# A change to a kernel

A Trainium2 kernel in raw Bass. Each change is traced through the code before it is run; then its result is given, and at the end why.

## The kernel

This version passes the check below. Parts that the changes do not touch are left out, as marked.

~~~python
from contextlib import ExitStack
import concourse.bass as bass
from concourse import mybir
F32 = mybir.dt.float32
F32R = mybir.dt.float32r
ALU = mybir.AluOpType
ACT = mybir.ActivationFunctionType
AX_X = mybir.AxisListType.X
P = 128
LAYERS = 2
HEADS = 8
BANK = 512
GROUPS = 32
# ... lines 14 to 20 stand in the diff
    between, after = [None] * SLOTS, [None] * SLOTS
    for u in range(SLOTS):
        if u % 4 == 3:
            between[u] = ("pv", 0, u // 4)
        if u % 4 == 0:
            between[u] = ("pv", 1, (u // 4 - 1) % 4)
    after[0], between[1] = ("vt", 0), ("vt", 1)
# ... lines 28 to 51 stand in the diff
    PAIRS = HEADS // 2
    D = C // HEADS
    SCALE = float(D) ** -0.5
    HALF = T // 2
    NC8 = T // P
    TURNS = LAYERS * IMAGES
    assert D == 64 and KC == 4 and PAIRS == 4 and HALF == BANK and NC8 * 2 == SLOTS
    with ExitStack() as ctx:
        def sb(name, shape, dt=F32):
# ... lines 61 to 72 stand in the diff
        klo = sb("k_lo", [P, 2, 2, T], F32R)
        vt = sb("v_channels", [P, T])
        vst = sb("v_pixels", [P, NC8, 4, D], F32R)
        probs = [sb(f"probs{i}", [P, T]) for i in range(4)]
        pt = [sb(f"probs_t{n}", [P, 2, NC8, 256], F32R) for n in ("hi", "lo")]
        o_half = sb("o_half", [P, 256])
        o_sum = sb("o_sum", [P, BANK])
        o_hi = sb("o_hi", [P, BANK], F32R)
# ... lines 81 to 83 left out
        bias = sb("bias", [P, LAYERS * PAIRS, 3])
        gnw = sb("gnw", [P, LAYERS, KC])
        gnb = sb("gnb", [P, LAYERS, KC])
# ... lines 87 to 93 stand in the diff
        cvar = sb("cvar", [P, KC])
        rstd = sb("rstd", [P, KC])
        power = sb("power", [P, KC])
        coef_a0 = sb("coef_a0", [P, KC])
        coef_a = sb("coef_a", [P, KC])
        coef_b = sb("coef_b", [P, KC])
# ... lines 100 to 102 left out
        ps_s = [ctx.enter_context(nc.psum_tensor(f"ps_scores{i}", [P, T], F32)) for i in range(2)]
        ps_t = ctx.enter_context(nc.psum_tensor("ps_transposed", [P, T], F32))
        ps_m = [ctx.enter_context(nc.psum_tensor(f"ps_small{i}", [P, BANK], F32)) for i in range(2)]
# ... lines 106 to 114 left out
        small_free = [sem(f"small_free{i}") for i in range(2)]
        to_act = sem("to_act")
        to_dve = sem("to_dve")
        hi_out = sem("hi_out")
        q_out = sem("q_out")
# ... lines 120 to 137 stand in the diff
        moments_ready = sem("moments_ready")
        var_ready = sem("var_ready")
        rstd_ready = sem("rstd_ready")
        coef_ready = sem("coef_ready")
        xn_ready = sem("xn_ready")
        x_hi = sem("x_hi")
        x_split = sem("x_split")
# ... lines 145 to 184 stand in the diff
                    for part in (HI, LO):
                        sp.dma_start(qst[part * D:part * D + D, par, h, :].bitcast(F32), nat[h * D:h * D + D, part, :].bitcast(F32)).then_inc(q_stacked, 16)
            def stack_k(par):
                sp.wait_ge(k_out, 1).then_inc(k_out, -1)
                for h in range(2):
# ... lines 190 to 244 stand in the diff
                h, qb = head_of(u), u // 2
                for half in range(2):
                    cols = slice(half * HALF, (half + 1) * HALF)
                    for n, k in enumerate((khi, klo)):
                        last = nc.tensor.matmul(ps_s[u % 2][:, cols], qst[:, par, h, qb * P:(qb + 1) * P], k[:, par, h, cols], start=n == 0, stop=n == 1)
                last.then_inc(scores_ready, 1)
            def transposes(u):
                pe.wait_ge(probs_ready, 1).then_inc(probs_ready, -1)
                for s in range(2):
                    pe.wait_ge(t_lo, 1).then_inc(t_lo, -1)
                    for c in range(4 * s, 4 * s + 4):
                        last = nc.tensor.transpose(ps_t[:, c * P:(c + 1) * P], probs[u % 4][:, c * P:(c + 1) * P], ident[:])
                    last.then_inc(t_ready, 1)
            def attend(key, h):
                out = start_small(key)
                for c in range(NC8):
                    for part in (HI, LO):
                        last = nc.tensor.matmul(out[:, 0:256], vst[:, c, 2 * h:2 * h + 2, :].rearrange("p a d -> p (a d)"), pt[part][:, h, c, :],
                                                start=c == 0 and part == HI, stop=c == NC8 - 1 and part == LO)
                last.then_inc(to_act, 1)
            def turn_v(key, half):
                out = start_small(key)
                for c in range(4):
                    last = nc.tensor.transpose(out[:, c * P:(c + 1) * P], vt[:, (4 * half + c) * P:(4 * half + c + 1) * P], ident[:])
                last.then_inc(to_act, 1)
# ... lines 270 to 276 stand in the diff
                out = start_small(key)
                nc.tensor.matmul(out[:, 0:2 * KC], averager[:], moments[:].rearrange("p c s -> p (c s)"), start=True, stop=True).then_inc(to_dve, 1)
            def group_var(key):
                pe.wait_ge(moments_ready, 1).then_inc(moments_ready, -1)
                out = start_small(key)
                nc.tensor.matmul(out[:, 0:KC], averager[:], cvar[:], start=True, stop=True).then_inc(to_dve, 1)
            def read_out(key):
                pe.wait_ge(small_free[bank[key]], 1)
            def run(key):
                kind = key[1]
                if kind == "pv":
                    attend(key, key[2])
                elif kind == "vt":
# ... lines 290 to 316 stand in the diff
            with pe.Fori(0, TURNS):
                for p in range(PAIRS):
# ... lines 319 to 325 stand in the diff
                            read_out((p, "k", 1))
                            pe.sem_inc(k_out, 1)
# ... lines 328 to 337 stand in the diff
                        if u + 3 == SLOTS:
                            pe.wait_ge(k_stacked, 128).then_inc(k_stacked, -128)
                        scores((u + 3) % SLOTS, par if u + 3 < SLOTS else 1 - par)
# ... lines 341 to 344 left out
            read_out((0, "pv", 1, 3))
            pe.sem_inc(o_out, 1)
            for c in range(KC):
# ... lines 348 to 354 stand in the diff
                act.wait_ge(max_ready, 1).then_inc(max_ready, -1)
                nc.scalar.activation(probs[u % 4][:], ps_s[u % 2][:], ACT.Exp, bias=neg_max[:, u % 2:u % 2 + 1],
                                     accum_out=row_sum[:, u % 2:u % 2 + 1]).then_inc(exp_done, 1)
# ... lines 358 to 369 stand in the diff
                h, q = head_of(u), u // 2 % 2 * P
                for s in range(2):
                    act.wait_ge(t_ready, 1).then_inc(t_ready, -1)
                    nc.scalar.activation(pt[HI][:, h, 4 * s:4 * s + 4, q:q + P], ps_t[:, s * BANK:(s + 1) * BANK].rearrange("p (c q) -> p c q", q=P), ACT.Copy).then_inc(t_hi, 1)
            def run(p, item, bias_of):
# ... lines 375 to 385 left out
                elif kind == "v":
                    add_bias_v(p, where[0], bias_of(2))
            def add_bias_v(p, half, bias_ap):
# ... lines 389 to 416 stand in the diff
                layer = i // IMAGES
                layer_next = (i + 1) // IMAGES % LAYERS
                layer_last = (i + TURNS - 1) // IMAGES % LAYERS
                for p in range(PAIRS):
                    pair = layer * PAIRS + p + 1 if p < 3 else layer_next * PAIRS
                    def bias_of(j):
                        return bias[:, bass.ds(pair, 1), j:j + 1].rearrange("p o j -> p (o j)")
                    after_last = None
                    for u, (between, after) in enumerate(zip(*schedule(p))):
# ... lines 426 to 443 stand in the diff
        def _(dve):
            def own(instruction):
                instruction.then_inc(dve_own, 1)
                dve.wait_ge(dve_own, 1).then_inc(dve_own, -1)
# ... lines 448 to 450 left out
            def inverse(u):
                dve.wait_ge(exp_done, 1).then_inc(exp_done, -1)
                dve.sem_inc(scores_free, 1)
                nc.vector.reciprocal(row_inv[:, u % 4:u % 4 + 1], row_sum[:, u % 2:u % 2 + 1]).then_inc(inv_ready, 1)
            def rest_qk(p, name, half, bias_ap):
# ... lines 456 to 458 left out
                nc.vector.scalar_tensor_tensor(out=nat[:, LO, cols], in0=ps_m[n][:], scalar=bias_ap, in1=nat[:, HI, cols].bitcast(F32),
                                               op0=ALU.add, op1=ALU.subtract).then_inc(small_free[n], 1)
            def sum_halves(p, h, qt):
# ... lines 462 to 464 left out
                nc.vector.tensor_tensor(o_sum[rows, (qt % 2) * 256:(qt % 2 + 1) * 256], ps_m[n][rows, 0:256], o_half[rows, :], ALU.add).then_inc(small_free[n], 1)
            def add_projection(p, half, c):
                dve.wait_ge(to_dve, 1).then_inc(to_dve, -1)
                n = bank[(p, "proj", half, c)]
                cols = slice(half * HALF, (half + 1) * HALF)
# ... lines 470 to 510 stand in the diff
                nc.vector.tensor_tensor(vst[:, 4 * half:4 * half + 4, 1:3, :], ps_m[n][:].rearrange("p (c h d) -> p c h d", c=4, h=2),
                                        vst[:, 4 * half:4 * half + 4, 0:4:3, :].bitcast(F32), ALU.subtract).then_inc(small_free[n], 1)
            def rest_t(u):
                h, q = head_of(u), u // 2 % 2 * P
                for s in range(2):
                    dve.wait_ge(t_hi, 1).then_inc(t_hi, -1)
                    nc.vector.tensor_tensor(pt[LO][:, h, 4 * s:4 * s + 4, q:q + P], ps_t[:, s * BANK:(s + 1) * BANK].rearrange("p (c q) -> p c q", q=P),
                                            pt[HI][:, h, 4 * s:4 * s + 4, q:q + P].bitcast(F32), ALU.subtract).then_inc(t_lo, 1)
            def run(p, item, bias_of):
# ... lines 520 to 522 left out
                if kind == "pv":
                    sum_halves(p, *where)
                elif kind == "vt":
                    rest_v(p, where[0])
# ... lines 527 to 543 stand in the diff
            nc.vector.memset(gate[:, 1, 0:1], 0.0)
            nc.vector.memset(gate[:, 1, 1:2], 1.0)
            nc.vector.memset(gnw[:, 1, :], 0.0)
# ... lines 547 to 551 left out
            own(nc.vector.tensor_scalar(obias[:, 0, :], obias[:, 0, :], oscale[:, 0:1], None, ALU.mult))
            for n in range(2):
# ... lines 554 to 582 stand in the diff
                for p in range(PAIRS):
                    pair = layer * PAIRS + p + 1 if p < 3 else layer_next * PAIRS
                    def bias_of(j):
# ... lines 586 to 606 stand in the diff
        @block.gpsimd
        def _(pool):
            def own(instruction):
                instruction.then_inc(pool_own, 1)
                pool.wait_ge(pool_own, 1).then_inc(pool_own, -1)
# ... lines 612 to 626 stand in the diff
            own(nc.gpsimd.memset(ident[:], 0.0))
            nc.gpsimd.affine_select(out=ident[:], in_=ident[:], compare_op=ALU.not_equal, fill=1.0, base=0,
                                    pattern=[[-1, P]], channel_multiplier=1).then_inc(const_ready, 1)
            per_group = C // GROUPS
            own(nc.gpsimd.memset(averager[:], 1.0 / per_group))
            by_group = averager[:].rearrange("p (g m) -> p g m", m=per_group)
            own(nc.gpsimd.affine_select(out=by_group, in_=by_group, compare_op=ALU.is_ge, fill=0.0, base=0,
# ... lines 634 to 656 stand in the diff
    import concourse.bacc as bacc
    from concourse.bass_utils import run_bass_kernel_spmd
    B, C, H, W = x.shape
# ... lines 660 to 673 left out
        "pb": np.stack([lay_channels(L0_conv_proj_b), lay_channels(L1_conv_b_proj)]),
    }
# ... lines 676 to 682 stand in the diff
~~~

## The check

Each version is built for the chip and then run in the instruction-level simulator with its race detector on. The run must end, and the outputs must be finite and agree with the reference within bounds. A version can fail by a data race, a semaphore race, a deadlock, NaN or inf, wrong values, a read of memory that it has not written, or a refusal by the build. The simulator fills memory that was never written with NaN and refuses most reads of bytes that still belong to an earlier tile. The race detector takes semaphore waits and drains, with what follows from them, as order. Queue order serves between TensorE's matmuls and transposes, except in the row-tile case below; on another engine it does not order a compute instruction's write after an earlier compute instruction's read, whatever the distance. It also counts as data races, when nothing orders them, two engines on one PSUM bank and 32-partition quadrant, reads included; two matmuls from different row tiles of one tiling mode into one bank and quadrant; and two Pool instructions in which different Q7 cores both read or both write the same 16 partitions, the cores being counted from each operand's start partition. A wait on an engine's compute instruction covers its earlier compute instructions. Most reads of SBUF or PSUM bytes last written under another tensor's name are refused, padding included.

## Change 1, to the kernel above

~~~diff
--- before.py
+++ after.py
@@ -14,7 +14,16 @@
 EPS = 1e-6
 HI, LO = 0, 1
 SLOTS = 16
+STATS_PAIR = 1
+MEAN_SLOT, VAR_SLOT = 9, 15
 NORM_PAIR = 2
+NORM_SLOT = 6
+X_SLOTS = [(2, 10, 0, 0), (2, 11, 0, 1), (2, 12, 0, 2), (2, 14, 0, 3),
+           (2, 15, 1, 0), (3, 0, 1, 1), (3, 3, 1, 2), (3, 4, 1, 3)]
+K_OUT_SLOT = 11
+O_OUT_SLOTS = (1, 9)
+ACC_OUT_SLOT = 4
+SPLIT_W = {"v": (3, 4), "o": (6, 7), "q": (10, 11), "k": (14, 15)}
 def head_of(u):
     return u % 2
 def schedule(p):
@@ -28,24 +37,16 @@
     for c in range(4):
         after[2 + c] = ("proj", 1, c)
         after[11 + c] = ("proj", 0, c)
-    if p < 3:
-        places = {2: ("q", 0), 5: ("q", 1), 6: ("v", 0), 9: ("k", 0), 10: ("k", 1), 14: ("v", 1)}
-    else:
-        places = {5: ("q", 0), 6: ("q", 1), 9: ("k", 0), 10: ("k", 1), 13: ("v", 0), 14: ("v", 1)}
-    for u, item in places.items():
+    for u, item in {2: ("q", 0), 5: ("q", 1), 6: ("v", 0), 9: ("k", 0), 10: ("k", 1), 14: ("v", 1)}.items():
         between[u] = item
-    if p == NORM_PAIR:
-        after[9], after[10] = ("mean",), ("var",)
+    if p == STATS_PAIR:
+        after[MEAN_SLOT], after[VAR_SLOT] = ("mean",), ("var",)
     return between, after
 def group_banks():
     order = [(p, *item) for p in range(4) for pair in zip(*schedule(p)) for item in pair if item]
     assert len(order) % 2 == 0
     return {key: n % 2 for n, key in enumerate(order)}
-def q_out_slot(p):
-    return 1 + schedule(p)[0].index(("q", 1))
-K_OUT_SLOT = 11
-O_OUT_SLOTS = (1, 9)
-ACC_OUT_SLOT = 6
+Q_OUT_SLOT = 1 + schedule(0)[0].index(("q", 1))
 def build(nc, x, w, b, gn, pb, y):
     IMAGES, C, T = x.shape
     KC = C // P
@@ -61,12 +62,11 @@
             return ctx.enter_context(nc.sbuf_tensor(name, shape, dt))
         def sem(name):
             return ctx.enter_context(nc.semaphore(name))
-        split_w = nc.dram_tensor("split_w", (LAYERS * PAIRS, P, 4, 2, 512), F32, kind="Internal").ap()
         xs = sb("xs", [P, 2, KC, T], F32R)
         raw = sb("raw", [P, KC, T])
         acc = sb("acc", [P, KC, T])
-        wt = [sb(f"w_{n}", [P, 2, KC, P], F32R) for n in "qkv"]
-        wp = sb("w_proj", [P, 2, KC, P], F32R)
+        wt = {n: sb(f"w_{n}", [P, 2, KC, P], F32R) for n in "qkvo"}
+        stage = sb("w_stage", [P, KC, P])
         nat = sb("nat", [P, 2, T], F32R)
         qst = sb("q_stack", [P, 2, 2, T], F32R)
         khi = sb("k_hi", [P, 2, 2, T], F32R)
@@ -87,7 +87,6 @@
         gate = sb("gate", [P, LAYERS, 2])
         oscale = sb("oscale", [P, LAYERS])
         obias = sb("obias", [P, LAYERS, KC])
-        zero = sb("zero", [P, 1])
         stats = sb("stats", [P, KC, 2, 6])
         moments = sb("moments", [P, KC, 2])
         gmean = sb("gmean", [P, KC])
@@ -120,18 +119,21 @@
         k_out = sem("k_out")
         q_stacked = sem("q_stacked")
         k_stacked = sem("k_stacked")
-        w_used = sem("w_used")
-        w_ready = [sem(f"w_ready_{n}") for n in "qkv"]
-        wp_used = sem("wp_used")
-        wp_ready = sem("wp_ready")
+        w_first = [sem(f"w_first{i}") for i in range(3)]
+        stage_ready = sem("stage_ready")
+        stage_used = sem("stage_used")
+        wq_hi = sem("wq_hi")
+        wq_lo = sem("wq_lo")
+        w_hi = sem("w_hi")
+        w_ready = {n: sem(f"w_ready_{n}") for n in "qkvo"}
         o_out = sem("o_out")
+        o_hi_done = sem("o_hi_done")
         o_split = sem("o_split")
-        o_hi_done = sem("o_hi_done")
-        acc_ready = sem("acc_ready")
+        acc_ready = [sem(f"acc_ready{c}") for c in range(KC)]
         acc_done = sem("acc_done")
         out_ready = sem("out_ready")
-        stored = sem("stored")
-        copied = sem("copied")
+        stored = [sem(f"stored{c}") for c in range(KC)]
+        raw_first = [sem(f"raw_first{c}") for c in range(KC)]
         raw_ready = sem("raw_ready")
         raw_used = sem("raw_used")
         dve_own = sem("dve_own")
@@ -145,40 +147,24 @@
         params = sem("params")
         const_ready = sem("const_ready")
         pool_own = sem("pool_own")
-        w_raw = [sem(f"w_raw{i}") for i in range(2)]
-        w_hi = sem("w_hi")
-        w_lo = sem("w_lo")
-        w_stored = sem("w_stored")
         bank = group_banks()
-        w_slots = [probs[0], probs[1], probs[2], probs[3]]
-        LP = LAYERS * PAIRS
-        def pt_flat(part, s):
-            return pt[part][:, s].rearrange("p c q -> p (c q)")
+        KINDS = "qkvo"
+        def first_w(t, kind):
+            at = acc[:, 2, 0:BANK] if kind == "v" else acc[:, t, KINDS.index(kind) * BANK:(KINDS.index(kind) + 1) * BANK]
+            return at.rearrange("p (k m) -> p k m", k=KC)
         block = ctx.enter_context(nc.Block())
         @block.sync
         def _(sp):
+            for c in range(KC):
+                sp.dma_start(raw[:, c, :], x[0, c * P:(c + 1) * P, :]).then_inc(raw_first[c], 16)
+            sp.dma_start(acc[:, 0, :], w[0, :, 0:2, :].rearrange("p s n -> p (s n)")).then_inc(w_first[0], 16)
+            sp.dma_start(acc[:, 2, 0:BANK], w[0, :, 2, :]).then_inc(w_first[1], 16)
             sp.dma_start(bias[:], b.rearrange("t p j -> p t j")).then_inc(params, 16)
             sp.dma_start(gnw[:, 0, :], gn[0]).then_inc(params, 16)
             sp.dma_start(gnb[:, 0, :], gn[1]).then_inc(params, 16)
             sp.dma_start(obias[:], pb.rearrange("l p c -> p l c")).then_inc(params, 16)
-            for t in range(2):
-                for h in range(2):
-                    sp.dma_start(probs[2 * t + h][:], w[t, :, 2 * h:2 * h + 2, :].rearrange("p s n -> p (s n)")).then_inc(w_raw[t], 16)
-            sp.dma_start(raw[:], x[0].rearrange("(c p) t -> p c t", p=P)).then_inc(raw_ready, 16)
-            for t in range(LP):
-                s = t % 2
-                sp.wait_ge(w_lo, 1).then_inc(w_lo, -1)
-                for part in (HI, LO):
-                    sp.dma_start(split_w[t, :, :, part, :], pt_flat(part, s).bitcast(F32).rearrange("p (s n) -> p s n", s=4)).then_inc(w_stored, 16)
-                if t + 2 < LP:
-                    for h in range(2):
-                        sp.dma_start(probs[2 * s + h][:], w[t + 2, :, 2 * h:2 * h + 2, :].rearrange("p s n -> p (s n)")).then_inc(w_raw[s], 16)
-                sp.wait_ge(w_stored, 32 * (t + 1))
-                if t == 0:
-                    for j in range(3):
-                        sp.dma_start(wt[j][:].bitcast(F32), split_w[0, :, j].rearrange("p a (k m) -> p a k m", k=KC)).then_inc(w_ready[j], 16)
-                    sp.dma_start(wp[:].bitcast(F32), split_w[0, :, 3].rearrange("p a (k m) -> p a k m", k=KC)).then_inc(wp_ready, 16)
-            sp.dma_start(y[0:IMAGES].rearrange("i (a c) t -> (i a) (c t)", a=16), x.rearrange("i (a c) t -> (i a) (c t)", a=16)).then_inc(copied, 16)
+            sp.dma_start(acc[:, 1, :], w[1, :, 0:2, :].rearrange("p s n -> p (s n)")).then_inc(w_first[2], 16)
+            sp.dma_start(stage[:].rearrange("p k m -> p (k m)"), w[1, :, 2, :]).then_inc(stage_ready, 16)
             def stack_q(par):
                 sp.wait_ge(q_out, 1).then_inc(q_out, -1)
                 for h in range(2):
@@ -190,55 +176,65 @@
                     for dst, part in ((khi, HI), (klo, LO)):
                         for up in range(2):
                             sp.dma_start(dst[up * D:up * D + D, par, h, :].bitcast(F32), nat[h * D:h * D + D, part, :].bitcast(F32)).then_inc(k_stacked, 16)
-            def load_w(j, t):
-                sp.wait_ge(w_used, 1).then_inc(w_used, -1)
-                sp.dma_start(wt[j][:].bitcast(F32), split_w[bass.ds(t, 1), :, j].rearrange("o p a (k m) -> (o p) a k m", k=KC)).then_inc(w_ready[j], 16)
-            stack_q(0)
-            load_w(0, 1)
-            stack_k(0)
-            load_w(1, 1)
-            load_w(2, 1)
-            def store_image(at):
-                for c in range(KC):
-                    sp.wait_ge(out_ready, 1).then_inc(out_ready, -1)
-                    sp.dma_start(y[bass.ds(at, 1), c * P:(c + 1) * P, :].rearrange("o p t -> (o p) t"), acc[:, c, :]).then_inc(stored, 16)
-                sp.wait_ge(stored, KC * 16).then_inc(stored, -KC * 16)
-            with sp.Fori(0, TURNS) as i:
-                layer = i // IMAGES
+            def stage_w(kind, t):
+                sp.wait_ge(stage_used, 1).then_inc(stage_used, -1)
+                sp.dma_start(stage[:].rearrange("p k m -> p (k m)"),
+                             w[bass.ds(t, 1), :, KINDS.index(kind), :].rearrange("o p n -> (o p) n")).then_inc(stage_ready, 16)
+            def store(c, at):
+                sp.wait_ge(out_ready, 1).then_inc(out_ready, -1)
+                sp.dma_start(y[bass.ds(at, 1), c * P:(c + 1) * P, :].rearrange("o p t -> (o p) t"), acc[:, c, :]).then_inc(stored[c], 16)
+            def is_stored(c):
+                sp.wait_ge(stored[c], 16).then_inc(stored[c], -16)
+            def turn(i, layer, source, this, following, next_one):
                 layer_next = (i + 1) // IMAGES % LAYERS
                 for p in range(PAIRS):
-                    sp.wait_ge(wp_used, 1).then_inc(wp_used, -1)
-                    sp.dma_start(wp[:].bitcast(F32), split_w[bass.ds(layer * PAIRS + p, 1), :, 3].rearrange("o p a (k m) -> (o p) a k m", k=KC)).then_inc(wp_ready, 16)
-                    if p == 1:
-                        sp.wait_ge(raw_used, KC).then_inc(raw_used, -KC)
-                        sp.dma_start(raw[:], y[bass.ds(i + 1 + (i + 1) // IMAGES, 1)].rearrange("o (c p) t -> p (o c) t", p=P)).then_inc(raw_ready, 16)
-                    after = layer * PAIRS + p + 2 if p < 2 else layer_next * PAIRS + p - 2
+                    g2 = layer * PAIRS + p + 2 if p < 2 else layer_next * PAIRS + p - 2
+                    if p == 0:
+                        sp.wait_ge(raw_used, 2 * KC).then_inc(raw_used, -2 * KC)
+                        sp.dma_start(raw[:], following[bass.ds(next_one, 1)].rearrange("o (c p) t -> p (o c) t", p=P)).then_inc(raw_ready, 16)
+                    stage_w("o", layer * PAIRS + p)
+                    if p == 0:
+                        store(0, i)
                     stack_q((p + 1) % 2)
-                    load_w(0, after)
                     if p == 0:
-                        store_image(i + IMAGES)
-                        sp.wait_ge(copied, 16)
-                        sp.dma_start(acc[:], y[bass.ds(i + layer, 1)].rearrange("o (c p) t -> p (o c) t", p=P)).then_inc(acc_ready, 16)
+                        for c in range(1, KC):
+                            store(c, i)
+                            is_stored(c - 1)
+                            sp.dma_start(acc[:, c - 1, :], source[bass.ds(this, 1), (c - 1) * P:c * P, :].rearrange("o p t -> (o p) t")).then_inc(acc_ready[c - 1], 16)
+                    stage_w("q", g2)
+                    if p == 0:
+                        is_stored(KC - 1)
+                        sp.dma_start(acc[:, KC - 1, :], source[bass.ds(this, 1), (KC - 1) * P:C, :].rearrange("o p t -> (o p) t")).then_inc(acc_ready[KC - 1], 16)
                     stack_k((p + 1) % 2)
-                    load_w(1, after)
-                    load_w(2, after)
-            store_image(TURNS + IMAGES)
-            for j in range(3):
-                sp.wait_ge(w_ready[j], 16)
+                    stage_w("k", g2)
+                    stage_w("v", g2)
+            stack_q(0)
+            stack_k(0)
+            with sp.Fori(0, IMAGES - 1) as i:
+                turn(i, 0, x, i, x, i + 1)
+            with sp.Fori(IMAGES - 1, IMAGES) as i:
+                turn(i, 0, x, i, y, i - IMAGES + 2)
+            with sp.Fori(IMAGES, TURNS) as i:
+                turn(i, 1, y, i - IMAGES + 1, y, (i + 1) % IMAGES + 1)
+            for c in range(KC):
+                store(c, TURNS)
+            for c in range(KC):
+                is_stored(c)
+            sp.wait_ge(stage_ready, 16)
         @block.tensor
         def _(pe):
             def start_small(key):
                 n = bank[key]
                 pe.wait_ge(small_free[n], 1).then_inc(small_free[n], -1)
                 return ps_m[n]
-            def project_in(j, key, half):
+            def project_in(kind, key, half):
                 if half == 0:
-                    pe.wait_ge(w_ready[j], 16).then_inc(w_ready[j], -16)
+                    pe.wait_ge(w_ready[kind], 1).then_inc(w_ready[kind], -1)
                 out = start_small(key)
                 cols = slice(half * HALF, (half + 1) * HALF)
                 terms = [(wl, xl, k) for k in range(KC) for wl, xl in ((HI, HI), (HI, LO), (LO, HI))]
                 for n, (wl, xl, k) in enumerate(terms):
-                    last = nc.tensor.matmul(out[:], wt[j][:, wl, k, :], xs[:, xl, k, cols], start=n == 0, stop=n == len(terms) - 1)
+                    last = nc.tensor.matmul(out[:], wt[kind][:, wl, k, :], xs[:, xl, k, cols], start=n == 0, stop=n == len(terms) - 1)
                 last.then_inc(to_act, 1)
             def scores(u, par):
                 pe.wait_ge(scores_free, 1).then_inc(scores_free, -1)
@@ -270,7 +266,7 @@
             def project_out(key, c):
                 out = start_small(key)
                 for n, (wl, o) in enumerate(((HI, o_hi), (HI, o_lo), (LO, o_hi))):
-                    last = nc.tensor.matmul(out[:], wp[:, wl, c, :], o[:], start=n == 0, stop=n == 2)
+                    last = nc.tensor.matmul(out[:], wt["o"][:, wl, c, :], o[:], start=n == 0, stop=n == 2)
                 last.then_inc(to_dve, 1)
             def group_mean(key):
                 pe.wait_ge(moments_ready, 1).then_inc(moments_ready, -1)
@@ -290,27 +286,27 @@
                     turn_v(key, key[2])
                 elif kind == "proj":
                     if key[2:] == (0, 0):
-                        pe.wait_ge(wp_ready, 16).then_inc(wp_ready, -16)
+                        pe.wait_ge(w_ready["o"], 1).then_inc(w_ready["o"], -1)
                     if key[3] == 0:
                         pe.wait_ge(o_split, 1).then_inc(o_split, -1)
                     project_out(key, key[3])
                 elif kind in "qkv":
-                    project_in("qkv".index(kind), key, key[2])
+                    project_in(kind, key, key[2])
                 elif kind == "mean":
                     group_mean(key)
                 elif kind == "var":
                     group_var(key)
             pe.wait_ge(const_ready, 2)
-            group_mean((NORM_PAIR, "mean"))
-            group_var((NORM_PAIR, "var"))
-            pe.wait_ge(x_split, KC).then_inc(x_split, -KC)
+            group_mean((STATS_PAIR, "mean"))
+            group_var((STATS_PAIR, "var"))
             for kind, out in (("q", q_out), ("k", k_out), ("v", None)):
                 for half in range(2):
+                    if kind == "q":
+                        pe.wait_ge(x_split, KC).then_inc(x_split, -KC)
                     run((3, kind, half))
                 if out is not None:
                     read_out((3, kind, 1))
                     pe.sem_inc(out, 1)
-            pe.wait_ge(wp_ready, 16).then_inc(wp_ready, -16)
             pe.wait_ge(k_stacked, 128).then_inc(k_stacked, -128)
             for u in range(3):
                 scores(u, 0)
@@ -319,7 +315,7 @@
                     par = p % 2
                     for u, (between, after) in enumerate(zip(*schedule(p))):
                         transposes(u)
-                        if u == q_out_slot(p):
+                        if u == Q_OUT_SLOT:
                             read_out((p, "q", 1))
                             pe.sem_inc(q_out, 1)
                         if u == K_OUT_SLOT:
@@ -328,10 +324,11 @@
                         if u in O_OUT_SLOTS:
                             read_out((p, "pv", 1, 3 if u == O_OUT_SLOTS[0] else 1))
                             pe.sem_inc(o_out, 1)
-                        if p == 0 and u == ACC_OUT_SLOT:
-                            read_out((p, "proj", 1, 3))
+                        if p == 0 and ACC_OUT_SLOT <= u < ACC_OUT_SLOT + KC:
+                            if u == ACC_OUT_SLOT + KC - 1:
+                                read_out((p, "proj", 1, KC - 1))
                             pe.sem_inc(acc_done, 1)
-                        if p == PAIRS - 1 and u == 5:
+                        if p == PAIRS - 1 and between in (("q", 0), ("q", 1)):
                             pe.wait_ge(x_split, KC).then_inc(x_split, -KC)
                         if between:
                             run((p, *between))
@@ -348,7 +345,7 @@
                 run((0, "proj", 1, c))
             read_out((0, "proj", 1, 2))
             read_out((0, "proj", 1, 3))
-            pe.sem_inc(acc_done, 1)
+            pe.sem_inc(acc_done, KC)
         @block.scalar
         def _(act):
             def exps(u):
@@ -358,12 +355,11 @@
             def round_qk(p, name, half, bias_ap):
                 act.wait_ge(to_act, 1).then_inc(to_act, -1)
                 nc.scalar.activation(nat[:, HI, half * HALF:(half + 1) * HALF], ps_m[bank[(p, name, half)]][:], ACT.Identity, bias=bias_ap).then_inc(hi_out, 1)
-                if half == 1:
-                    act.sem_inc(w_used, 1)
             def round_v(p, half):
                 act.wait_ge(to_act, 1).then_inc(to_act, -1)
                 nc.scalar.activation(vst[:, 4 * half:4 * half + 4, 0:4:3, :], ps_m[bank[(p, "vt", half)]][:].rearrange("p (c h d) -> p c h d", c=4, h=2), ACT.Copy).then_inc(hi_out, 1)
             def finish(c, at):
+                act.wait_ge(acc_done, 1).then_inc(acc_done, -1)
                 nc.scalar.activation(acc[:, c, :], acc[:, c, :], ACT.Identity, bias=obias[:, bass.ds(at, 1), c:c + 1].rearrange("p o c -> p (o c)"),
                                      scale=oscale[:, bass.ds(at, 1)]).then_inc(out_ready, 1)
             def round_t(u):
@@ -389,28 +385,34 @@
                 act.wait_ge(to_act, 1).then_inc(to_act, -1)
                 n = bank[(p, "v", half)]
                 nc.scalar.activation(vt[:, half * HALF:(half + 1) * HALF], ps_m[n][:], ACT.Identity, bias=bias_ap).then_inc(small_free[n], 1)
-                if half == 1:
-                    act.sem_inc(w_used, 1)
             def far_half(p, h, qt):
                 act.wait_ge(to_act, 1).then_inc(to_act, -1)
                 nc.scalar.activation(o_half[h * D:(h + 1) * D, :], ps_m[bank[(p, "pv", h, qt)]][(1 - h) * D:(2 - h) * D, 0:256], ACT.Copy).then_inc(hi_out, 1)
             def normalise(c):
                 nc.scalar.activation(raw[:, c, :], raw[:, c, :], ACT.Identity, bias=coef_b[:, c:c + 1], scale=coef_a[:, c:c + 1]).then_inc(xn_ready, 1)
-            for t in range(LP):
-                act.wait_ge(w_raw[t % 2], 32 * (t // 2 + 1))
-                if t >= 2:
-                    act.wait_ge(w_stored, 32 * (t - 1))
-                flat = pt_flat(HI, t % 2)
-                nc.scalar.activation(flat[:, 0:512], probs[2 * (t % 2)][:, 0:512], ACT.Copy, scale=SCALE)
-                nc.scalar.activation(flat[:, 512:1024], probs[2 * (t % 2)][:, 512:1024], ACT.Copy)
-                nc.scalar.activation(flat[:, 1024:2048], probs[2 * (t % 2) + 1][:], ACT.Copy).then_inc(w_hi, 1)
+            def round_w(kind, source):
+                nc.scalar.activation(wt[kind][:, HI], source, ACT.Copy, scale=SCALE if kind == "q" else 1.0).then_inc(wq_hi if kind == "q" else w_hi, 1)
+            def round_staged(kind):
+                act.wait_ge(stage_ready, 16).then_inc(stage_ready, -16)
+                round_w(kind, stage[:])
+            def round_o():
+                act.wait_ge(o_out, 1).then_inc(o_out, -1)
+                nc.scalar.activation(o_hi[:], o_sum[:], ACT.Copy).then_inc(o_hi_done, 1)
+            act.wait_ge(w_first[0], 16)
+            round_w("q", first_w(0, "q"))
+            round_w("k", first_w(0, "k"))
+            act.wait_ge(w_first[1], 16)
+            round_w("v", first_w(0, "v"))
             act.wait_ge(coef_ready, 1).then_inc(coef_ready, -1)
             for c in range(KC):
                 normalise(c)
             for kind in "qkv":
                 for half in range(2):
                     run(3, (kind, half), lambda j: bias[:, 0, j:j + 1])
-            act.wait_ge(w_stored, 32 * LP)
+                if kind == "q":
+                    act.wait_ge(w_first[2], 16)
+                if kind != "v":
+                    round_w(kind, first_w(1, kind))
             exps(0)
             exps(1)
             with act.Fori(0, TURNS) as i:
@@ -426,18 +428,21 @@
                         run(p, after_last, bias_of)
                         round_t(u)
                         exps((u + 2) % SLOTS)
+                        if u in O_OUT_SLOTS:
+                            round_o()
                         run(p, between, bias_of)
                         after_last = after
                         if p == 0 and ACC_OUT_SLOT <= u < ACC_OUT_SLOT + KC:
-                            if u == ACC_OUT_SLOT:
-                                act.wait_ge(acc_done, 1).then_inc(acc_done, -1)
                             finish(u - ACC_OUT_SLOT, layer_last)
-                        if p == NORM_PAIR and u >= 12:
-                            if u == 12:
+                        for kind, (hi_slot, _) in SPLIT_W.items():
+                            if u == hi_slot:
+                                round_staged(kind)
+                        if p == NORM_PAIR and NORM_SLOT <= u < NORM_SLOT + KC:
+                            if u == NORM_SLOT:
                                 act.wait_ge(coef_ready, 1).then_inc(coef_ready, -1)
-                            normalise(u - 12)
+                            normalise(u - NORM_SLOT)
             far_half(0, 1, 3)
-            act.wait_ge(acc_done, 1).then_inc(acc_done, -1)
+            round_o()
             for c in range(KC):
                 finish(c, LAYERS - 1)
         @block.vector
@@ -470,41 +475,58 @@
                 nc.vector.tensor_tensor(acc[:, c, cols], ps_m[n][:], acc[:, c, cols], ALU.add).then_inc(small_free[n], 1)
             def channel_stats(n):
                 c, half = n // 2, n % 2
-                if n == 0:
-                    dve.wait_ge(raw_ready, 16).then_inc(raw_ready, -16)
-                own(nc.vector.bn_stats(stats[:, c, half, :], raw[:, c, half * HALF:(half + 1) * HALF]))
+                nc.vector.bn_stats(stats[:, c, half, :], raw[:, c, half * HALF:(half + 1) * HALF]).then_inc(dve_own, 1)
             def channel_moments():
+                dve.wait_ge(dve_own, 2 * KC).then_inc(dve_own, -2 * KC)
                 for c in range(KC):
                     last = nc.vector.bn_aggr(moments[:, c, :], stats[:, c])
                 last.then_inc(moments_ready, 1)
-            def group_means():
+            def last_step():
+                dve.wait_ge(dve_own, 1).then_inc(dve_own, -1)
+            def group_mean():
                 dve.wait_ge(to_dve, 1).then_inc(to_dve, -1)
-                n = bank[(NORM_PAIR, "mean")]
-                own(nc.vector.tensor_copy(gmean[:], ps_m[n][:, 0:2 * KC].rearrange("p (c s) -> p c s", s=2)[:, :, 0]))
-                dve.sem_inc(small_free[n], 1)
-                own(nc.vector.tensor_tensor(cvar[:], moments[:, :, 0], gmean[:], ALU.subtract))
-                own(nc.vector.tensor_tensor(cvar[:], cvar[:], cvar[:], ALU.mult))
+                nc.vector.tensor_copy(gmean[:], ps_m[bank[(STATS_PAIR, "mean")]][:, 0:2 * KC].rearrange("p (c s) -> p c s", s=2)[:, :, 0]).then_inc(dve_own, 1)
+            def deviation():
+                last_step()
+                dve.sem_inc(small_free[bank[(STATS_PAIR, "mean")]], 1)
+                nc.vector.tensor_tensor(cvar[:], moments[:, :, 0], gmean[:], ALU.subtract).then_inc(dve_own, 1)
+            def deviation_squared():
+                last_step()
+                nc.vector.tensor_tensor(cvar[:], cvar[:], cvar[:], ALU.mult).then_inc(dve_own, 1)
+            def channel_variance():
+                last_step()
                 nc.vector.tensor_tensor(cvar[:], cvar[:], moments[:, :, 1], ALU.add).then_inc(moments_ready, 1)
-            def group_vars():
+            def group_variance():
                 dve.wait_ge(to_dve, 1).then_inc(to_dve, -1)
-                n = bank[(NORM_PAIR, "var")]
-                own(nc.vector.tensor_scalar(rstd[:], ps_m[n][:, 0:KC], EPS, None, ALU.add))
-                dve.sem_inc(small_free[n], 1)
-                dve.sem_inc(var_ready, 1)
-            def coefficients(at):
+                n = bank[(STATS_PAIR, "var")]
+                nc.vector.tensor_scalar(rstd[:], ps_m[n][:, 0:KC], EPS, None, ALU.add).then_inc(var_ready, 1)
+            def coef_1(at):
                 dve.wait_ge(rstd_ready, 1).then_inc(rstd_ready, -1)
-                w_ap = gnw[:, bass.ds(at, 1), :].rearrange("p o c -> p (o c)")
-                b_ap = gnb[:, bass.ds(at, 1), :].rearrange("p o c -> p (o c)")
-                on = gate[:, bass.ds(at, 1), 0:1].rearrange("p o c -> p (o c)")
-                off = gate[:, bass.ds(at, 1), 1:2].rearrange("p o c -> p (o c)")
-                own(nc.vector.tensor_tensor(coef_a0[:], rstd[:], w_ap, ALU.mult))
-                own(nc.vector.tensor_tensor(coef_b[:], gmean[:], coef_a0[:], ALU.mult))
-                own(nc.vector.tensor_tensor(coef_b[:], b_ap, coef_b[:], ALU.subtract))
-                own(nc.vector.tensor_scalar(coef_b[:], coef_b[:], on, None, ALU.mult))
-                nc.vector.tensor_scalar(coef_a[:], coef_a0[:], on, off, ALU.mult, ALU.add).then_inc(coef_ready, 1)
-            def round_x(c):
-                dve.wait_ge(xn_ready, 1).then_inc(xn_ready, -1)
-                nc.vector.tensor_copy(xs[:, HI, c, :], raw[:, c, :]).then_inc(x_hi, 1)
+                dve.sem_inc(small_free[bank[(STATS_PAIR, "var")]], 1)
+                nc.vector.tensor_tensor(coef_a0[:], rstd[:], gnw[:, bass.ds(at, 1), :].rearrange("p o c -> p (o c)"), ALU.mult).then_inc(dve_own, 1)
+            def coef_2(at):
+                last_step()
+                nc.vector.tensor_tensor(coef_b[:], gmean[:], coef_a0[:], ALU.mult).then_inc(dve_own, 1)
+            def coef_3(at):
+                last_step()
+                nc.vector.tensor_tensor(coef_b[:], gnb[:, bass.ds(at, 1), :].rearrange("p o c -> p (o c)"), coef_b[:], ALU.subtract).then_inc(dve_own, 1)
+            def coef_4(at):
+                last_step()
+                nc.vector.tensor_scalar(coef_b[:], coef_b[:], gate[:, bass.ds(at, 1), 0:1].rearrange("p o c -> p (o c)"), None, ALU.mult).then_inc(dve_own, 1)
+            def coef_5(at):
+                last_step()
+                nc.vector.tensor_scalar(coef_a[:], coef_a0[:], gate[:, bass.ds(at, 1), 0:1].rearrange("p o c -> p (o c)"),
+                                        gate[:, bass.ds(at, 1), 1:2].rearrange("p o c -> p (o c)"), ALU.mult, ALU.add).then_inc(coef_ready, 1)
+            def round_x(half, c):
+                cols = slice(half * HALF, (half + 1) * HALF)
+                nc.vector.tensor_copy(xs[:, HI, c, cols], raw[:, c, cols]).then_inc(x_hi, 1)
+            def rest_wq(source):
+                dve.wait_ge(wq_hi, 1).then_inc(wq_hi, -1)
+                nc.vector.scalar_tensor_tensor(out=wt["q"][:, LO], in0=source, scalar=SCALE, in1=wt["q"][:, HI].bitcast(F32),
+                                               op0=ALU.mult, op1=ALU.subtract).then_inc(wq_lo, 1)
+            def pass_wq():
+                dve.wait_ge(wq_lo, 1).then_inc(wq_lo, -1)
+                dve.sem_inc(w_ready["q"], 1)
             def rest_v(p, half):
                 dve.wait_ge(hi_out, 1).then_inc(hi_out, -1)
                 n = bank[(p, "vt", half)]
@@ -527,17 +549,13 @@
                 elif kind in ("q", "k"):
                     rest_qk(p, kind, where[0], bias_of("qk".index(kind)))
                 elif kind == "proj":
-                    if p == 0 and tuple(where) == (0, 0):
-                        dve.wait_ge(acc_ready, 16).then_inc(acc_ready, -16)
-                    add_projection(p, *where)
-                    if tuple(where) == (1, KC - 1):
-                        dve.sem_inc(wp_used, 1)
-                elif kind == "mean":
-                    group_means()
-                elif kind == "var":
-                    group_vars()
+                    half, c = where
+                    if p == 0 and half == 0:
+                        dve.wait_ge(acc_ready[c], 16).then_inc(acc_ready[c], -16)
+                    add_projection(p, half, c)
             nc.vector.memset(vst[:].rearrange("p c a d -> p (c a d)").bitcast(F32), 0.0)
-            nc.vector.memset(acc[:].rearrange("p c t -> p (c t)"), 0.0)
+            nc.vector.memset(acc[:, 2, BANK:], 0.0)
+            nc.vector.memset(acc[:, 3, :], 0.0)
             nc.vector.memset(o_sum[:], 0.0)
             nc.vector.memset(gate[:, 0, 0:1], 1.0)
             nc.vector.memset(gate[:, 0, 1:2], 0.0)
@@ -554,29 +572,34 @@
                 dve.sem_inc(small_free[n], 1)
             dve.sem_inc(scores_free, 2)
             dve.sem_inc(t_lo, 2)
-            for t in range(LP):
-                dve.wait_ge(w_hi, 1).then_inc(w_hi, -1)
-                hi, lo = pt_flat(HI, t % 2).bitcast(F32), pt_flat(LO, t % 2)
-                if t >= 2:
-                    dve.wait_ge(w_stored, 32 * (t - 1))
-                nc.vector.scalar_tensor_tensor(out=lo[:, 0:512], in0=probs[2 * (t % 2)][:, 0:512], scalar=SCALE, in1=hi[:, 0:512], op0=ALU.mult, op1=ALU.subtract)
-                nc.vector.tensor_tensor(lo[:, 512:1024], probs[2 * (t % 2)][:, 512:1024], hi[:, 512:1024], ALU.subtract)
-                nc.vector.tensor_tensor(lo[:, 1024:2048], probs[2 * (t % 2) + 1][:], hi[:, 1024:2048], ALU.subtract).then_inc(w_lo, 1)
-            for n in range(2 * KC):
-                channel_stats(n)
+            rest_wq(first_w(0, "q"))
+            pass_wq()
+            for c in range(KC):
+                dve.wait_ge(raw_first[c], 16)
+                channel_stats(2 * c)
+                channel_stats(2 * c + 1)
             channel_moments()
-            group_means()
-            group_vars()
-            coefficients(0)
-            for c in range(KC):
-                round_x(c)
+            group_mean()
+            deviation()
+            deviation_squared()
+            channel_variance()
+            group_variance()
+            for step in (coef_1, coef_2, coef_3, coef_4, coef_5):
+                step(0)
+            dve.wait_ge(xn_ready, KC).then_inc(xn_ready, -KC)
+            for half in range(2):
+                for c in range(KC):
+                    round_x(half, c)
             for kind in "qk":
                 for half in range(2):
                     run(3, (kind, half), lambda j: bias[:, 0, j:j + 1])
-            dve.wait_ge(w_stored, 32 * LP)
+                if kind == "q":
+                    rest_wq(first_w(1, "q"))
+                    pass_wq()
             maxima(0)
             maxima(1)
             inverse(0)
+            inverse(1)
             with dve.Fori(0, TURNS) as i:
                 layer = i // IMAGES
                 layer_next = (i + 1) // IMAGES % LAYERS
@@ -586,21 +609,34 @@
                         return bias[:, bass.ds(pair, 1), j:j + 1].rearrange("p o j -> p (o j)")
                     after_last = None
                     for u, (between, after) in enumerate(zip(*schedule(p))):
-                        inverse((u + 1) % SLOTS)
                         maxima((u + 2) % SLOTS)
                         run(p, after_last, bias_of)
                         rest_t(u)
+                        inverse((u + 2) % SLOTS)
                         run(p, between, bias_of)
                         after_last = after
-                        if p == NORM_PAIR:
-                            if u < 8:
-                                channel_stats(u)
-                            if u == 8:
-                                channel_moments()
-                            if u == 11:
-                                coefficients(layer_next)
-                        if p == PAIRS - 1 and u < KC:
-                            round_x(u)
+                        if u == SPLIT_W["q"][1]:
+                            rest_wq(stage[:])
+                        if u == SPLIT_W["q"][1] + 1:
+                            pass_wq()
+                            dve.sem_inc(stage_used, 1)
+                        if p == STATS_PAIR and u < 2 * KC:
+                            if u == 0:
+                                dve.wait_ge(raw_ready, 16).then_inc(raw_ready, -16)
+                            channel_stats(u)
+                        if p == STATS_PAIR and u == 2 * KC:
+                            channel_moments()
+                        if p == STATS_PAIR and MEAN_SLOT < u <= MEAN_SLOT + 4:
+                            (group_mean, deviation, deviation_squared, channel_variance)[u - MEAN_SLOT - 1]()
+                        if p == NORM_PAIR and u == 0:
+                            group_variance()
+                        if p == NORM_PAIR and 0 < u < NORM_SLOT:
+                            (coef_1, coef_2, coef_3, coef_4, coef_5)[u - 1](layer_next)
+                        for *at, half, c in X_SLOTS:
+                            if at == [p, u]:
+                                if half == 0:
+                                    dve.wait_ge(xn_ready, 1).then_inc(xn_ready, -1)
+                                round_x(half, c)
             sum_halves(0, 1, 3)
             for c in range(KC):
                 add_projection(0, 1, c)
@@ -612,15 +648,19 @@
             def scale_probs(u):
                 pool.wait_ge(inv_ready, 1).then_inc(inv_ready, -1)
                 nc.gpsimd.tensor_tensor(probs[u % 4][:], probs[u % 4][:], row_inv[:, u % 4:u % 4 + 1].to_broadcast([P, T]), ALU.mult).then_inc(probs_ready, 1)
-            def split_o():
-                pool.wait_ge(o_out, 1).then_inc(o_out, -1)
-                own(nc.gpsimd.tensor_tensor(o_hi[:], o_sum[:], zero[:, 0:1].to_broadcast([P, BANK]), ALU.add))
+            def rest_o():
+                pool.wait_ge(o_hi_done, 1).then_inc(o_hi_done, -1)
                 nc.gpsimd.tensor_tensor(o_lo[:], o_sum[:], o_hi[:].bitcast(F32), ALU.subtract).then_inc(o_split, 1)
-            def rest_x(c):
+            def rest_x(half, c):
                 pool.wait_ge(x_hi, 1).then_inc(x_hi, -1)
-                own(nc.gpsimd.tensor_tensor(xs[:, LO, c, :], raw[:, c, :], xs[:, HI, c, :].bitcast(F32), ALU.subtract))
+                cols = slice(half * HALF, (half + 1) * HALF)
+                own(nc.gpsimd.tensor_tensor(xs[:, LO, c, cols], raw[:, c, cols], xs[:, HI, c, cols].bitcast(F32), ALU.subtract))
                 pool.sem_inc(x_split, 1)
                 pool.sem_inc(raw_used, 1)
+            def rest_w(kind, source):
+                pool.wait_ge(w_hi, 1).then_inc(w_hi, -1)
+                own(nc.gpsimd.tensor_tensor(wt[kind][:, LO], source, wt[kind][:, HI].bitcast(F32), ALU.subtract))
+                pool.sem_inc(w_ready[kind], 1)
             def inverse_root():
                 pool.wait_ge(var_ready, 1).then_inc(var_ready, -1)
                 nc.gpsimd.tensor_tensor(rstd[:], rstd[:], power[:], ALU.pow).then_inc(rstd_ready, 1)
@@ -634,23 +674,32 @@
                                         pattern=[[-per_group, P // per_group], [0, per_group]], channel_multiplier=1))
             nc.gpsimd.affine_select(out=by_group, in_=by_group, compare_op=ALU.is_ge, fill=0.0, base=per_group - 1,
                                     pattern=[[per_group, P // per_group], [0, per_group]], channel_multiplier=-1).then_inc(const_ready, 1)
-            nc.gpsimd.memset(zero[:], 0.0)
             own(nc.gpsimd.memset(power[:], -0.5))
+            for kind in "kv":
+                rest_w(kind, first_w(0, kind))
             inverse_root()
-            for c in range(KC):
-                rest_x(c)
+            for half in range(2):
+                for c in range(KC):
+                    rest_x(half, c)
+            rest_w("k", first_w(1, "k"))
             scale_probs(0)
+            scale_probs(1)
             with pool.Fori(0, TURNS):
                 for p in range(PAIRS):
                     for u in range(SLOTS):
-                        scale_probs((u + 1) % SLOTS)
+                        scale_probs((u + 2) % SLOTS)
                         if u in O_OUT_SLOTS:
-                            split_o()
-                        if p == NORM_PAIR and u == 11:
+                            rest_o()
+                        for kind in "kvo":
+                            if u == SPLIT_W[kind][1]:
+                                rest_w(kind, stage[:])
+                                pool.sem_inc(stage_used, 1)
+                        if p == NORM_PAIR and u == 0:
                             inverse_root()
-                        if p == PAIRS - 1 and u < KC:
-                            rest_x(u)
-            split_o()
+                        for *at, half, c in X_SLOTS:
+                            if at == [p, u]:
+                                rest_x(half, c)
+            rest_o()
 def kernel(x, L0_conv_gn_w, L0_conv_gn_b, L0_conv_qkv_w, L0_conv_qkv_b, L0_conv_proj_w, L0_conv_proj_b,
            L1_conv_w_qkv, L1_conv_b_qkv, L1_conv_w_proj, L1_conv_b_proj):
     import numpy as np
@@ -676,7 +725,7 @@
     arrays = {k: np.ascontiguousarray(a) for k, a in arrays.items()}
     nc = bacc.Bacc("TRN2", target_bir_lowering=False, num_devices=1)
     aps = [nc.dram_tensor(n, a.shape, mybir.dt.from_np(a.dtype), kind="ExternalInput").ap() for n, a in arrays.items()]
-    y = nc.dram_tensor("y", (3 * B + 1, C, H * W), F32, kind="ExternalOutput").ap()
+    y = nc.dram_tensor("y", (2 * B + 1, C, H * W), F32, kind="ExternalOutput").ap()
     build(nc, *aps, y)
     r = run_bass_kernel_spmd(nc, [arrays], core_ids=[0])
-    return r.results[0]["y"][2 * B + 1:].reshape(B, C, H, W)
+    return r.results[0]["y"][B + 1:].reshape(B, C, H, W)
~~~

### Trace

1. The diff, hunk by hunk.
- Constants: new slots for statistics, normalisation and x rounding, plus `SPLIT_W = {"v": (3, 4), "o": (6, 7), "q": (10, 11), "k": (14, 15)}`; `ACC_OUT_SLOT` goes from 6 to 4.
- `schedule`: one places table for all pairs; "mean" and "var" move to pair 1, slots 9 and 15.
- Buffers: `split_w`, `wp` and `zero` go; `wt` becomes a dict over "qkvo"; `stage` [P, 4, 128] is new.
- Semaphores: `w_used`, `wp_used`, `wp_ready`, `w_raw`, `w_lo`, `w_stored` and `copied` go; `w_first`, `stage_ready`, `stage_used`, `wq_hi`, `wq_lo`, per-kind `w_ready`, and per-c `acc_ready`, `stored` and `raw_first` come.
- SP: first weights load into `acc` and `stage`; the turn is split into three loops; `y` is re-indexed.
- PE: the start wait on `wp_ready` goes; `wt["o"]` replaces `wp`; `x_split` and `acc_done` counts change.
- ACT: weights and `o_hi` are rounded here; the loop that used `pt` as weight scratch goes.
- DVE: that loop's other half goes, the statistics are spread over slots, and `inverse` runs two ahead.
- Pool: `rest_w`, `rest_o` and half-width `rest_x`; `scale_probs` runs two ahead.
- Host: `y` has 2B+1 images, and B+1 onward is returned.

2. Space. In KiB per partition: xs 32, raw 16, acc 16, wt 16, stage 2, nat 8, qst/khi/klo 48, vt 4, vst 8, probs 16, pt 32, o_half 1, o_sum/o_hi and the left-out o_lo taken as 2 each, so 6, ident and averager 1. That is 206 KiB, 210944 bytes. The small tensors add roughly 700 bytes, more with padding. The Trainium skill's SBUF page gives about 208 KiB usable, 212992 bytes. About 1300 bytes remain, so space does not point to a refusal.

3. Does the staging buffer keep its order? SP first loads v of t=1, then per pair o, q, k, v, each behind `sp.wait_ge(stage_used, 1)`. ACT consumes at slots 3 (v), 6 (o), 10 (q) and 14 (k). In pair 0, slot 3 takes v of 1, slot 6 takes o of 0, slot 10 takes q of 2 and slot 14 takes k of 2; pair 1 slot 3 takes v of 2. The order matches. `stage_used` rises only after the residue's completion (`own(...)` on Pool, `pass_wq` on DVE), and only one load is outstanding. The final wait takes the extra v load. Closed.

4. Can ACT overwrite `wt["o"]` while PE still reads it? The last reader is `after[5] = ("proj", 1, 3)`. ACT at slot 6 first runs `round_t(6)`, waiting twice on `t_ready` from `transposes(6)`, which PE issues after that matmul. A wait on an engine's compute instruction covers its earlier compute instructions. Pool writes LO after `w_hi`. Closed for overwriting.

5. Which write fills `wt["o"]` before its first read? Writers: `round_staged("o")` at slot 6 through `nc.scalar.activation(wt[kind][:, HI], source, ...)`, and `rest_w("o", stage[:])` at slot 7. The prologue rounds "q", "k" and "v" of t=0, then "q" and "k" of t=1. `first_w(..., "o")` is never called. Readers in trip 0, pair 0: `after[2 + c] = ("proj", 1, c)`, slots 2 to 5, giving `nc.tensor.matmul(out[:], wt["o"][:, wl, c, :], o[:], ...)`.
The wait on `w_ready["o"]` belongs to `key[2:] == (0, 0)`, slot 11, so (1, c) waits for no weight. The old version had `pe.wait_ge(wp_ready, 16)` before the loop and a `split_w[0, :, 3]` load behind it; both are removed. By step 4 the ACT write at slot 6 waits for `transposes(6)`, after these four matmuls, so the read comes first on every schedule.

6. Could an unseen memset fill it? The left-out lines are unchanged, and in the old file this buffer was `wp` while `wt` was a three-entry list. The only `memset` lines that the diff adds are for `acc[:, 2, BANK:]` and `acc[:, 3, :]`. No printed line writes `wt["o"]` at the start.

7. Is `pt` in the same position? `between[0] = ("pv", 1, 3)`: `(u // 4 - 1) % 4` at u=0 is 3. So at trip 0, slot 0, `attend(key, 1)` reads `pt[part][:, 1, c, :]` for all eight c, 256 columns each. Writers in the new version: `round_t(u)` and `rest_t(u)` with `h, q = head_of(u), ...`. Head 1 is first written at u=1.
PE at slot 0 has issued only `transposes(0)`, which feeds head 0. ACT's `round_t(1)` needs `t_ready` from `transposes(1)`, issued after the attend. Previously the weight loop wrote `flat[:, 0:2048]` of `pt[HI][:, s]` and the matching `lo` for s=0 and 1, all 8*256 columns of both heads. Those lines are gone and no printed line replaces them.

8. Does a zero operand hide this? `vst` is memset to 0.0, which made the old first product harmless for finite `pt`. Never-written memory holds NaN here, and NaN times 0 is NaN; the read itself is also of unwritten bytes. The result would pass through `o_half` and `o_sum` towards `acc` and `y[0]`. That image is not in `y[B + 1:]`, but the check does not excuse an unwritten read on that account.

9. Does anything stop the run before slot 0? PE's prologue waits for `x_split` twice, KC each. Pool supplies four per half after `x_hi`; DVE supplies `x_hi` after `xn_ready` reaches KC. Pool's earlier `rest_w` for k and v needs two `w_hi`, which ACT gives before waiting on `coef_ready`. `inverse_root` waits on `var_ready`, which DVE gives after `group_variance`. `w_ready` reaches 1 for q, k and v. `scores_free` starts at 2 and `inverse(0)` gives the third. No cycle appears.

10. Do the first weights survive in `acc`? `first_w(1, "k")` reads `acc[:, 1, 512:1024]`. DVE's first projection add comes at slot 3, far after `rest_w("k", ...)`, which precedes `scale_probs(0)`. That add follows `transposes(0)`, which needs `probs_ready` from Pool. Ordered.

11. `y` indices: output of turn i goes to y[i+1]. Layer 1 reads y[i-B+1], and the last layer-0 turn prefetches y[1]. That is stored in turn 1, so with B=2 the prefetch would be issued before the store. B is not shown and nothing is rested on it; any such fault would come later than slot 0.

12. Weighing. The earliest certain fault is in trip 0, pair 0, slot 0: the attend matmul reads head 1 of `probs_t`, whose accidental initialisation was removed. The unwritten `w_o` read at slots 2 to 5 follows for the same reason. NaN is the symptom of both, but the cause met first is a read of memory never written. Forecast: failure on that read.

Verdict before the run: it reads memory that it has not written, or goes out of bounds (chance of passing: 6 in 100).

### Result

The version read memory that it had not written, or went out of bounds.

~~~text
RuntimeError: Attempt to read data for sbuf tensor probs_thi (id: 24) accessed memory that's uninitialized
~~~

## Trying a fix

Step 7 found it: the message's `probs_thi` is `pt[HI]`, read by the slot 0 `attend` before head 1 is written. Step 5 finds the same slip on `wt["o"]`. Both, and `pt[LO]`, need zeros before DVE first releases `small_free`, since every reader waits on that.

~~~diff
--- before.py
+++ after.py
@@ -486,8 +486,7 @@
             def group_mean():
                 dve.wait_ge(to_dve, 1).then_inc(to_dve, -1)
-                nc.vector.tensor_copy(gmean[:], ps_m[bank[(STATS_PAIR, "mean")]][:, 0:2 * KC].rearrange("p (c s) -> p c s", s=2)[:, :, 0]).then_inc(dve_own, 1)
+                own(nc.vector.tensor_copy(gmean[:], ps_m[bank[(STATS_PAIR, "mean")]][:, 0:2 * KC].rearrange("p (c s) -> p c s", s=2)[:, :, 0]))
+                dve.sem_inc(small_free[bank[(STATS_PAIR, "mean")]], 1)
             def deviation():
-                last_step()
-                dve.sem_inc(small_free[bank[(STATS_PAIR, "mean")]], 1)
                 nc.vector.tensor_tensor(cvar[:], moments[:, :, 0], gmean[:], ALU.subtract).then_inc(dve_own, 1)
             def deviation_squared():
@@ -500,8 +499,9 @@
                 dve.wait_ge(to_dve, 1).then_inc(to_dve, -1)
                 n = bank[(STATS_PAIR, "var")]
-                nc.vector.tensor_scalar(rstd[:], ps_m[n][:, 0:KC], EPS, None, ALU.add).then_inc(var_ready, 1)
+                own(nc.vector.tensor_scalar(rstd[:], ps_m[n][:, 0:KC], EPS, None, ALU.add))
+                dve.sem_inc(small_free[n], 1)
+                dve.sem_inc(var_ready, 1)
             def coef_1(at):
                 dve.wait_ge(rstd_ready, 1).then_inc(rstd_ready, -1)
-                dve.sem_inc(small_free[bank[(STATS_PAIR, "var")]], 1)
                 nc.vector.tensor_tensor(coef_a0[:], rstd[:], gnw[:, bass.ds(at, 1), :].rearrange("p o c -> p (o c)"), ALU.mult).then_inc(dve_own, 1)
             def coef_2(at):
@@ -555,4 +555,7 @@
                     add_projection(p, half, c)
             nc.vector.memset(vst[:].rearrange("p c a d -> p (c a d)").bitcast(F32), 0.0)
+            for part in (HI, LO):
+                nc.vector.memset(pt[part][:, 1].rearrange("p c q -> p (c q)").bitcast(F32), 0.0)
+            nc.vector.memset(wt["o"][:].rearrange("p a k m -> p (a k m)").bitcast(F32), 0.0)
             nc.vector.memset(acc[:, 2, BANK:], 0.0)
             nc.vector.memset(acc[:, 3, :], 0.0)
@@ -688,7 +691,7 @@
                 for p in range(PAIRS):
                     for u in range(SLOTS):
-                        scale_probs((u + 2) % SLOTS)
                         if u in O_OUT_SLOTS:
                             rest_o()
+                        scale_probs((u + 2) % SLOTS)
                         for kind in "kvo":
                             if u == SPLIT_W[kind][1]:
~~~

The memsets precede an `own` and the `small_free` releases, so readers find zeros. Hidden faults are mended too. Pair 1 slot 11 `attend` and pair 2 `("vt", 0)` need banks that `deviation` and `coef_1` freed only after DVE waits for those items: deadlocks, hence earlier releases. `rest_o` at slot 9 followed `scale_probs(11)`, leaving its `o_sum` read unordered with the slot 11 write; it now goes first. Left-out waits and B remain risks. Chance of passing: 72 in 100.

The patched version passed the check.

The run confirms that the unwritten reads are gone; the patched version was not run on a chip. The zeros cure them by writing the bytes before PE is released. The bank releases and the `rest_o` order were not tested alone, so the run does not prove the forecast's deadlocks and race, which rest on reading the code; the slot 11 deadlock also rests on left-out lines of `sum_halves`. Given up: `scale_probs(u + 2)` ahead of `rest_o` at slots 1 and 9.

## Why change 1 failed

The deciding rule comes from the check: a plain matmul's read of SBUF that nothing has written is refused, whatever becomes of the result. Before the change, the prologue loops that used `pt` as weight scratch filled both heads by accident, and the load behind `wp_ready` filled the projection weights. The order of the new zeros comes from `own` and the `small_free` increments after them.

On a chip (not run) the product meets `vst` zeros. Even leftover NaN would reach only PSUM, `o_half`, `o_sum`, `o_hi`, `o_lo` and `acc`; `acc` goes to `y[0]`, is then reloaded from `source`, and `y[B + 1:]` is returned. The later matmuls restart with `start=True`. By the code, only the checker objects to this read.

The trace in hindsight. Step 7 decided it, and it holds.

Steps 5 and 6 name the unwritten `wt["o"]` at slots 2 to 5. The run stopped earlier, so the message does not show it; the patched version zeroes that buffer too.

Step 2's space sum rested on left-out small tensors and `o_lo`; the build did succeed. Step 9 looked for a cycle only before slot 0. It did not follow the banks that `deviation` and `coef_1` release later, which the patched version releases earlier. No step set the slot 9 `rest_o` read of `o_sum` against the slot 11 write, which the patched version orders.

Step 11's doubt about `y[1]` with B=2 rests on an unprinted B. The patched version leaves those lines alone and passed, so the check met no such fault at the B it used.

To carry over. When a change removes writes that ran before a loop, such as scratch use of a pipelined buffer or an initial weight load, check what the loop's first trip reads from that buffer before anything in the new version writes it. A zero on the other matmul operand does not excuse an unwritten read in this check.
